# A change to a kernel

A Trainium2 kernel in Tile for eight cores. Each change is traced through the code before it is run; then its result is given, and at the end why.

## The reference

~~~python
import numpy as np
import jax
import jax.numpy as jnp
def _softmax(x, axis=-1):
    return jax.nn.softmax(x, axis=axis)
def _gelu(x):
    return jax.nn.gelu(x, approximate=True)
def _silu(x):
    return jax.nn.silu(x)
def _sigmoid(x):
    return jax.nn.sigmoid(x)
def _layernorm(x, axis=-1, eps=1e-05):
    m = jnp.mean(x, axis=axis, keepdims=True)
    v = jnp.var(x, axis=axis, keepdims=True)
    return (x - m) / jnp.sqrt(v + eps)
def _scatter_add(tgt, idx, src, axis=0):
    return tgt.at[idx].add(src)
def _segment_sum(src, seg, n):
    return jax.ops.segment_sum(src, seg, n)
kernel_name = 'mk_xattn_ffn_d1_seqx_r4_8bca31'
def setup_float32(seed: int=0):
    np.random.seed(seed)
    _w = jnp.asarray
    def _rec_inputs():
        import jax
        import jax.numpy as jnp
        _rk = jax.random.key(0)
        x = 7.22e-05 + 1 * jax.random.normal(jax.random.fold_in(_rk, 1), (8, 512, 256), jnp.float32)
        _lenS = 512 - jax.random.randint(jax.random.fold_in(_rk, 7), (8,), 0, max(1, 512 // 4) + 1, jnp.int32)
        _lenS2 = 1024 - jax.random.randint(jax.random.fold_in(_rk, 8), (8,), 0, max(1, 1024 // 4) + 1, jnp.int32)
        _ctx_1024P = jax.random.normal(jax.random.fold_in(_rk, 11), (8, 16, 256), jnp.float32)
        _ctx_1024c = jax.random.dirichlet(jax.random.fold_in(_rk, 511), 0.3 * jnp.ones((16,), jnp.float32), (8, 1024))
        _ctx_1024t = jnp.einsum('bsk,bkd->bsd', _ctx_1024c, _ctx_1024P)
        _ctx_1024t = _ctx_1024t * jax.lax.rsqrt(jnp.mean(jnp.square(_ctx_1024t)) + 1e-12) * 0.953939
        ctx_1024 = -5.15168e-05 + 0.999825 * (_ctx_1024t + 0.3 * jax.random.normal(jax.random.fold_in(_rk, 611), (8, 1024, 256), jnp.float32))
        return (x, ctx_1024)
    x, ctx_1024 = _rec_inputs()
    def _L0_xattn_setup():
        import jax, jax.numpy as jnp
        import numpy as np
        HEAD_DIM = 64
        D_MODEL = 256
        key = jax.random.key(0)
        ks = jax.random.split(key, 6)
        B, S_NEW, S_CACHE, D = (4, 512, 1536, D_MODEL)
        w_scale = 1.0 / np.sqrt(D)
        return {'hidden_states': jax.random.normal(ks[0], (B, S_NEW, D), dtype=jnp.float32), 'cached_key': jax.random.normal(ks[1], (B, S_CACHE, D), dtype=jnp.float32), 'cached_value': jax.random.normal(ks[2], (B, S_CACHE, D), dtype=jnp.float32), 'Wq': jax.random.normal(ks[3], (D, D), dtype=jnp.float32) * w_scale, 'bq': jnp.zeros((D,), dtype=jnp.float32), 'Wk': jax.random.normal(ks[4], (D, D), dtype=jnp.float32) * w_scale, 'bk': jnp.zeros((D,), dtype=jnp.float32), 'Wv': jax.random.normal(ks[5], (D, D), dtype=jnp.float32) * w_scale, 'bv': jnp.zeros((D,), dtype=jnp.float32)}
    _L0_xattn_all = _L0_xattn_setup()
    _L0_xattn_in = {k: v for k, v in _L0_xattn_all.items() if k in ('Wq', 'bq', 'Wk', 'bk', 'Wv', 'bv')}
    del _L0_xattn_all
    def _L0_ffn_setup():
        import jax, jax.numpy as jnp
        import numpy as np
        E, D, F = (8, 256, 1024)
        LN_EPS = 1e-05
        key = jax.random.key(0)
        k = jax.random.split(key, 8)
        x = jax.random.normal(k[0], (4, 512, D), jnp.float32)
        centroids = jax.random.normal(k[1], (E, D), jnp.float32) * 0.1
        ln_g = jnp.ones((E, D), jnp.float32)
        ln_b = jnp.zeros((E, D), jnp.float32)
        w1 = jax.random.normal(k[2], (E, F, D), jnp.float32) * (1.0 / np.sqrt(D))
        b1 = jnp.zeros((E, F), jnp.float32)
        w2 = jax.random.normal(k[3], (E, D, F), jnp.float32) * (1.0 / np.sqrt(F))
        b2 = jnp.zeros((E, D), jnp.float32)
        return {'input_features': x, 'centroids': centroids, 'ln_g': ln_g, 'ln_b': ln_b, 'w1': w1, 'b1': b1, 'w2': w2, 'b2': b2}
    _L0_ffn_all = _L0_ffn_setup()
    _L0_ffn_in = {k: v for k, v in _L0_ffn_all.items() if k in ('centroids', 'ln_g', 'ln_b', 'w1', 'b1', 'w2', 'b2')}
    del _L0_ffn_all
    return {'x': x, 'ctx_1024': ctx_1024, 'L0_xattn_Wq': _L0_xattn_in['Wq'], 'L0_xattn_bq': _L0_xattn_in['bq'], 'L0_xattn_Wk': _L0_xattn_in['Wk'], 'L0_xattn_bk': _L0_xattn_in['bk'], 'L0_xattn_Wv': _L0_xattn_in['Wv'], 'L0_xattn_bv': _L0_xattn_in['bv'], 'L0_ffn_centroids': _L0_ffn_in['centroids'], 'L0_ffn_ln_g': _L0_ffn_in['ln_g'], 'L0_ffn_ln_b': _L0_ffn_in['ln_b'], 'L0_ffn_w1': _L0_ffn_in['w1'], 'L0_ffn_b1': _L0_ffn_in['b1'], 'L0_ffn_w2': _L0_ffn_in['w2'], 'L0_ffn_b2': _L0_ffn_in['b2']}
def reference_float32(x, ctx_1024, L0_xattn_Wq, L0_xattn_bq, L0_xattn_Wk, L0_xattn_bk, L0_xattn_Wv, L0_xattn_bv, L0_ffn_centroids, L0_ffn_ln_g, L0_ffn_ln_b, L0_ffn_w1, L0_ffn_b1, L0_ffn_w2, L0_ffn_b2):
    import jax
    import jax.numpy as jnp
    def _L0_xattn_ref(hidden_states, cached_key, cached_value, Wq, bq, Wk, bk, Wv, bv):
        import jax, jax.numpy as jnp
        import numpy as np
        HEAD_DIM = 64
        D_MODEL = 256
        q = jnp.einsum('bsd,ed->bse', hidden_states, Wq) + bq
        new_k = jnp.einsum('bsd,ed->bse', hidden_states, Wk) + bk
        new_v = jnp.einsum('bsd,ed->bse', hidden_states, Wv) + bv
        k = jnp.concatenate([cached_key, new_k], axis=1)
        v = jnp.concatenate([cached_value, new_v], axis=1)
        scale = 1.0 / jnp.sqrt(jnp.asarray(HEAD_DIM, dtype=q.dtype))
        scores = jnp.einsum('bqd,bkd->bqk', q, k) * scale
        probs = jax.nn.softmax(scores, axis=-1)
        out = jnp.einsum('bqk,bkd->bqd', probs, v)
        return out
    def _L0_ffn_ref(input_features, centroids, ln_g, ln_b, w1, b1, w2, b2):
        import jax, jax.numpy as jnp
        import numpy as np
        E, D, F = (8, 256, 1024)
        LN_EPS = 1e-05
        x = input_features.reshape(-1, D)
        aff = jax.lax.stop_gradient(x) @ centroids.T
        assign = jnp.argmax(aff, axis=1)
        onehot = jax.nn.one_hot(assign, E, dtype=x.dtype)
        mu = jnp.mean(x, axis=-1, keepdims=True)
        var = jnp.mean((x - mu) ** 2, axis=-1, keepdims=True)
        xhat = (x - mu) * jax.lax.rsqrt(var + LN_EPS)
        xn = xhat[None, :, :] * ln_g[:, None, :] + ln_b[:, None, :]
        h = jax.nn.relu(jnp.einsum('etd,efd->etf', xn, w1) + b1[:, None, :])
        y = x[None, :, :] + jnp.einsum('etf,edf->etd', h, w2) + b2[:, None, :]
        alpha = jax.nn.sigmoid(x @ centroids.T)
        a = alpha.T[:, :, None]
        gated = a * y + (1.0 - a) * x[None, :, :]
        out = jnp.einsum('te,etd->td', onehot, gated)
        return out.reshape(input_features.shape)
    x = x + _L0_xattn_ref(_layernorm(x, axis=-1), ctx_1024, ctx_1024, L0_xattn_Wq, L0_xattn_bq, L0_xattn_Wk, L0_xattn_bk, L0_xattn_Wv, L0_xattn_bv)
    x = x + _L0_ffn_ref(_layernorm(x, axis=-1), L0_ffn_centroids, L0_ffn_ln_g, L0_ffn_ln_b, L0_ffn_w1, L0_ffn_b1, L0_ffn_w2, L0_ffn_b2)
    return x
_drawn_inputs = setup_float32
def setup_float32(seed=0):
    import zlib
    import numpy as np
    out = dict(_drawn_inputs(seed))
    spreads = {'L0_xattn_bq': (0.0, 0.1),
     'L0_xattn_bk': (0.0, 0.1),
     'L0_xattn_bv': (0.0, 0.1),
     'L0_ffn_ln_g': (1.0, 0.2),
     'L0_ffn_ln_b': (0.0, 0.285),
     'L0_ffn_b1': (0.0, 0.281),
     'L0_ffn_b2': (0.0, 0.1)}
    factors = {}
    for name, (base, spread) in spreads.items():
        noise = np.random.default_rng([zlib.crc32(name.encode()), seed]).standard_normal(out[name].shape)
        drawn = base * np.exp(spread * noise) if base else spread * noise
        out[name] = jnp.asarray(drawn.astype(out[name].dtype))
    for name, factor in factors.items():
        out[name] = (out[name] * factor).astype(out[name].dtype)
    return out
def setup_inputs():
    return {k: jnp.asarray(v).astype(jnp.bfloat16) for k, v in setup_float32(0).items()}
def reference(**inputs):
    out = reference_float32(**{k: v.astype(jnp.float32) for k, v in inputs.items()})
    return jax.tree.map(lambda v: v.astype(jnp.bfloat16), out)
~~~

## The kernel

This version passes the check below. Parts that the changes do not touch are left out, as marked.

~~~python
from contextlib import ExitStack
from concourse import bass, dve_ops, mybir
from concourse.libnrt import PhysicalAddress, get_dma_mask_from_physical, logical_to_physical_core_id
F32 = mybir.dt.float32
F16 = mybir.dt.float16
BF16 = mybir.dt.bfloat16
I32 = mybir.dt.int32
ALU = mybir.AluOpType
ACT = mybir.ActivationFunctionType
AX = mybir.AxisListType
ET = mybir.EngineType
EPS = 1e-5
# ... lines 13 to 18 stand in the diff
        "x": (("core_a", "core_b", "hbm"), None, None),
        "ctx_1024": (("core_a", "core_b", "hbm"), None, None),
    }
def kernel(tc, ins, outs):
    nc = tc.nc
# ... lines 24 to 27 left out
    with (
        tc.sbuf_pool(name="consts", bufs=1) as cp,
        tc.sbuf_pool(name="weights", bufs=1) as wp,
        tc.sbuf_pool(name="acts", bufs=1) as ap_,
        tc.sbuf_pool(name="work", bufs=2) as kp,
        tc.manual_schedule(engines={ET.PE, ET.Activation, ET.DVE, ET.Pool}),
    ):
        pp = stack.enter_context(tc.psum_pool(name="psum", bufs=1))
        psum = pp.tile([128, 8, 512], F32, name="psum")
        turn = {"swap": 0, "up": 0, "down": 0}
        def view(ap, shape, dtype):
            n = 1
            for d in shape:
                n *= d
            if dtype is not F32:
                ap = ap.bitcast(dtype)
            ap = ap[:, 0:n]
# ... lines 45 to 50 stand in the diff
            return view(psum[:, 6 + t, :], shape, dtype)
# ... lines 52 to 58 stand in the diff
            turn["down"] += 1
            return psum[:, 4 + t, :]
        x_sb = ap_.tile([128, 4, 256], BF16, name="x_sb")
        xv = x_d.rearrange("b (p i) d -> p (b i) d", i=4)
        for h in range(2):
            nc.sync.dma_start(out=x_sb[:, 2 * h:2 * h + 2, :], in_=xv[:, 2 * h:2 * h + 2, :])
        wT = {n: wp.tile([128, 2, 256], BF16, name=f"w{n}T") for n in ("q", "k", "v")}
        ctxT = ap_.tile([128, 2, 1024], BF16, name="ctxT")
        v_ctx = ap_.tile([128, 8, 260], BF16, name="v_ctx")
# ... lines 68 to 74 left out
        bqk = cp.tile([4, 128], BF16, name="bqk")
        bv = cp.tile([128, 256], BF16, name="bv")
        w1T, w2T = [], []
        for e in range(0, 8, 2):
            a = wp.tile([128, 2, 2048], BF16, name=f"w1T{e}")
            nc.sync.dma_start_transpose(out=a[:], in_=ins["L0_ffn_w1"][e:e + 2].rearrange("e f d -> (e f) d"))
            b = wp.tile([128, 8, 512], BF16, name=f"w2T{e}")
# ... lines 82 to 86 left out
        ones = cp.tile([128, 128], F16, name="ones")
        nc.vector.memset(ones[:], 1.0)
        warm = cp.tile([128, 512], F16, name="warm")
        nc.vector.memset(warm[:], 0.0)
        ident = cp.tile([128, 128], F16, name="ident")
        nc.gpsimd.affine_select(out=ident[:], in_=ones[:], compare_op=ALU.is_equal, fill=0.0,
# ... lines 93 to 95 left out
        nc.gpsimd.dma_start(out=bv[:], in_=ins["L0_xattn_bv"].rearrange("(o d) -> o d", o=1).to_broadcast([128, 256]))
        cA = cp.tile([128, 2], F32, name="cA")
        nc.vector.memset(cA[:, 0:1], 1.0)
        nc.vector.memset(cA[:, 1:2], 1.0 + EPS)
        cB = cp.tile([128, 2], F32, name="cB")
        nc.vector.memset(cB[:, 0:1], EPS)
        nc.vector.memset(cB[:, 1:2], EPS * EPS)
        junk = cp.tile([128, 2], F32, name="junk")
        nc.scalar.activation(out=junk[:], in_=cA[:], func=ACT.Sqrt)
        one8 = cp.tile([128, 1], F32, name="one8")
        nc.vector.memset(one8[:], 1.0)
        mhalf = cp.tile([128, 4], F32, name="mhalf")
        nc.vector.memset(mhalf[:], -0.5)
        v_new = ap_.tile([128, 4, 260], F16, name="v_new")
        nc.vector.memset(v_ctx[:, :, 256:257], 1.0)
        nc.vector.memset(v_new[:, :, 256:257], 1.0)
        identb = cp.tile([128, 128], BF16, name="identb")
# ... lines 113 to 119 stand in the diff
        rstd = cp.tile([128, 4], F32, name="rstd1")
        xn = ap_.tile([128, 4, 256], F16, name="xn")
        xnT = ap_.tile([128, 2, 512], F16, name="xnT")
        def xn_stats(i):
            nc.vector.bn_stats(out=st[:, i, :], in_=x_sb[:, i, :])
        def xn_aggr(i):
            nc.vector.bn_aggr(out=mv[:, i, :], in_=st[:, i, :])
        def xn_rstd(g):
            nc.scalar.activation(out=rstd[:, 2 * g:2 * g + 2], in_=mv[:, 2 * g:2 * g + 2, 1], func=ACT.Sqrt,
                                 bias=cB[:, 0:1])
        def xn_rec(g):
            nc.vector.reciprocal(out=rstd[:, 2 * g:2 * g + 2], in_=rstd[:, 2 * g:2 * g + 2])
        def xn_norm(i):
            nc.vector.tensor_scalar(out=xn[:, i, :], in0=x_sb[:, i, :], scalar1=mv[:, i, 0:1],
                                    scalar2=rstd[:, i:i + 1], op0=ALU.subtract, op1=ALU.mult)
        def xn_tr(g):
            pt = swap((2, 256), F16)
            for j in range(2):
                for k in range(2):
                    nc.tensor.transpose(pt[:, k, j * 128:(j + 1) * 128], xn[:, 2 * g + j, k * 128:(k + 1) * 128],
                                        ident[:])
# ... lines 141 to 171 left out
        def proj(nm, dst, bo, c0, n, banks, engs):
# ... lines 173 to 176 left out
            for ke in range(2):
                ps = banks[ke]
# ... lines 179 to 182 left out
                else:
                    sb = 4 if nm == "q" else 2
                    nc.scalar.activation(out=dst[:, ke, c0:c0 + n], in_=ps[:, 0:n], func=ACT.Identity,
                                         bias=bqkT[:, sb + ke:sb + ke + 1], scale=0.125 if nm == "q" else 1.0)
        proj("q", qT, 0, 0, 256, (bank(0), bank(1)), (nc.vector, nc.scalar))
        proj("k", kT, 2, 0, 512, (bank(5), bank(3)), (nc.vector, nc.scalar))
        nc.scalar.activation(out=junk[:], in_=cA[:], func=ACT.Exp)
        def v_proj(g):
            ps = swap((2, 256))
            for j in range(2):
                i = 2 * g + j
                for kd in range(2):
                    nc.tensor.matmul(ps[:, j, :], xnT[:, kd, i * 128:(i + 1) * 128], wT["v"][:, kd, :],
                                     start=kd == 0, stop=kd == 1)
            nc.vector.tensor_tensor(out=v_new[:, 2 * g:2 * g + 2, 0:256], in0=ps,
                                    in1=bv[:].rearrange("p (o d) -> p o d", o=1).to_broadcast([128, 2, 256]),
                                    op=ALU.add)
        for nm, r0, r1 in (("centroids", 112, 128), ("b1", 0, 64), ("b2", 64, 80), ("ln_g", 80, 96), ("ln_b", 96, 112)):
            nc.gpsimd.dma_start(out=stage[r0:r1, :], in_=ins[f"L0_ffn_{nm}"].rearrange("e (t p) -> (e t) p", p=128))
        par = cp.tile([128, 128], F32, name="par")
        cT = cp.tile([128, 2, 2, 8], F16, name="cT")
        b1T = lambda e, t: par[:, e * 8 + t:e * 8 + t + 1]
        b2T = lambda e, t: par[:, 64 + e * 2 + t:65 + e * 2 + t]
        gT = lambda e, t: par[:, 80 + e * 2 + t:81 + e * 2 + t]
        bT = lambda e, t: par[:, 96 + e * 2 + t:97 + e * 2 + t]
        upper = cp.tile([128, 128], F16, name="upper")
# ... lines 209 to 215 stand in the diff
                                    base=0, pattern=[[1, 128]], channel_multiplier=-1)
# ... lines 217 to 223 stand in the diff
        def late_params_a():
            pst = bank(1, (128,), BF16)
            nc.tensor.transpose(pst, stage[:], identb[:])
            nc.vector.tensor_copy(out=par[:], in_=pst)
            nc.vector.tensor_copy(out=c16[:], in_=par[:, 112:128].rearrange("p (e t) -> p t e", t=2))
        def late_params_b():
            cen = par[:, 112:128].rearrange("p (e t) -> p t e", t=2)
            cc_ = cp.tile([128, 2, 8], F32, name="cc_")
            pc = bank(2, (8,))
            for k in range(2):
                nc.tensor.matmul(pc, ones[:], c16[:, k, :], start=k == 0, stop=k == 1)
            for k in range(2):
                nc.vector.scalar_tensor_tensor(out=cc_[:, k, :], in0=pc, scalar=-1.0 / 256, in1=cen[:, k, :],
                                               op0=ALU.mult, op1=ALU.add)
            nc.vector.tensor_copy(out=cT[:, 0, :, :], in_=cc_[:])
            nc.vector.tensor_tensor(out=cT[:, 1, :, :], in0=cc_[:], in1=cT[:, 0, :, :], op=ALU.subtract)
        S, P, NM, M3, PT, X1, H_, HT, XH, C, PA, MI = ({} for _ in range(12))
        M2 = ap_.tile([128, NT, 2], F32, name="M2")
        R2 = ap_.tile([128, NT, 2], F32, name="R2")
        oh = ap_.tile([128, NT, 8], F16, name="oh")
        ohc = ap_.tile([128, NT, 8], F16, name="ohc")
        mxs = ap_.tile([128, NT, 8], F32, name="mxs")
        def Smm(i, j):
            if i >= NT:
                return
            ps = bank((4, 5, 2, 3, 0, 1, 4, 5, 3, 0, 1, 4)[3 * i + j])
            for k in range(2):
                rhs = ctxT[:, k, j * 512:(j + 1) * 512] if j < 2 else kT[:, k, :]
                nc.tensor.matmul(ps, qT[:, k, i * 128:(i + 1) * 128], rhs, start=k == 0, stop=k == 1)
            S[i, j] = ps
        def Smax(i, j):
            if i >= NT:
                return
            if j == 0:
                M3[i] = kp.tile([128, 3], F32, name="m3", bufs=3)
            nc.vector.tensor_reduce(out=M3[i][:, j:j + 1], in_=S[i, j], axis=AX.X, op=ALU.max)
            if j == 2:
                NM[i] = kp.tile([128, 1], F32, name="nmax", bufs=3)
                nc.vector.tensor_reduce(out=NM[i][:], in_=M3[i][:], axis=AX.X, op=ALU.max, negate=True)
        def Pexp(i):
            if i >= NT:
                return
            for j in range(3):
                P[i, j] = kp.tile([128, 512], F16, name=f"P{j}")
                nc.scalar.activation(out=P[i, j][:], in_=S[i, j], func=ACT.Exp, bias=NM[i][:])
        def PTr(i, j, b=None):
            pt = swap((4, 128), F16) if b is None else bank(b, (4, 128), F16)
# ... lines 271 to 277 stand in the diff
        PO = {}
        def PV(i, between={}):
            po = bank((2, 2, 5, 3)[i])
            for c in range(12):
                rhs = v_ctx[:, c, 0:257] if c < 8 else v_new[:, c - 8, 0:257]
                if c in between:
                    between[c]()
                nc.tensor.matmul(po[:, 0:257], PT[i, c // 4][:, c % 4, :], rhs, start=c == 0, stop=c == 11)
            PO[i] = po
        def ln_a(i):
            po = PO[i]
            rec = kp.tile([128, 1], F32, name="rec")
            nc.vector.reciprocal(out=rec[:], in_=po[:, 256:257])
            X1[i] = ap_.tile([128, 256], F16, name=f"x1_{i}")
            nc.vector.scalar_tensor_tensor(out=X1[i][:], in0=po[:, 0:256], scalar=rec[:], in1=x_sb[:, i, :],
                                           op0=ALU.mult, op1=ALU.add)
        S6 = {}
        def ln_b(i, step=None):
            if step in (None, 0):
                S6[i] = kp.tile([128, 6], F32, name="s6")
                nc.vector.bn_stats(out=S6[i][:], in_=X1[i][:])
            if step in (None, 1):
                nc.vector.bn_aggr(out=M2[:, i, :], in_=S6[i][:])
        def ln_c(i):
            nc.vector.scalar_tensor_tensor(out=R2[:, i, :], in0=cA[:], scalar=M2[:, i, 1:2], in1=cB[:],
                                           op0=ALU.mult, op1=ALU.add)
            nc.gpsimd.tensor_tensor(out=R2[:, i, :], in0=R2[:, i, :], in1=mhalf[:, 0:2], op=ALU.pow)
        def ln_d(i):
            XH[i] = ap_.tile([128, 256], F16, name=f"xh{i}")
            nc.vector.tensor_scalar(out=XH[i][:], in0=X1[i][:], scalar1=M2[:, i, 0:1], scalar2=R2[:, i, 1:2],
                                    op0=ALU.subtract, op1=ALU.mult)
        def ln_e(i):
            cs = kp.tile([128, 2], F32, name="cs")
            nc.gpsimd.tensor_tensor(out=cs[:, 0:1], in0=R2[:, i, 0:1], in1=one8[:], op=ALU.add)
            nc.gpsimd.tensor_tensor(out=cs[:, 1:2], in0=R2[:, i, 0:1], in1=M2[:, i, 0:1], op=ALU.mult)
            C[i] = ap_.tile([128, 256], F32, name=f"C{i}")
# ... lines 314 to 320 stand in the diff
            if i < 1:
                nc.scalar.copy(out=HT[i][:], in_=pt)
# ... lines 323 to 329 stand in the diff
        def route(i, step):
            if i < 0:
                return
            if step == 0:
                nc.vector.max(out=mxs[:, i, :], in_=PA[i])
            elif step == 1:
                MI[i] = kp.tile([128, 8], mybir.dt.uint32, name="mi")
                nc.vector.max_index(out=MI[i][:], in_max=mxs[:, i, :], in_values=PA[i])
            else:
# ... lines 339 to 353 stand in the diff
            Smax(0, j)
        late_params_a()
        proj("q", qT, 0, 256, 256, (swap(), swap()), (nc.scalar, nc.scalar))
        Pexp(0)
        Smm(1, 0)
# ... lines 359 to 366 left out
        for i in range(2):
# ... lines 368 to 372 left out
            if p >= 0:
                xTr(p)
                ln_b(p)
            Smm(i + 2, 1)
            Smax(i + 2, 1)
            if p >= 0:
                ln_c(p)
            PTr(i, 2)
            if p >= 0:
                aff(p)
            Pexp(i + 1)
            PV(i, {10: (lambda: Smm(i + 2, 2))})
            if p >= 0:
                for s in range(3):
                    route(p, s)
                ln_d(p)
                ln_e(p)
# ... lines 390 to 392 left out
        PTr(2, 0)
        Pexp(3)
        PTr(2, 1)
        PTr(2, 2, 3)
        PV(2)
# ... lines 398 to 404 stand in the diff
        PTr(3, 1)
# ... lines 406 to 598 stand in the diff
                                logical_to_physical_core_id(arm.logical + r, arm.node_id_4, trn_type="TRN2"), dst
                            ).bit_count()
                            for r in range(r0, r1)
                        )
                        cc.wait_inc(cc.sems[2 * a + r0 // 4], total, acquire=[ev[:, r0:r1, a, :]])
                        nc.sync.dma_start(out=ov[:, r0:r1, a, :], in_=ev[:, r0:r1, a, :])
        stack.close()
~~~

## The check

Each version is built for the chip and then run in the instruction-level simulator with its race detector on. The run must end, and the outputs must be finite and agree with the reference within bounds. A version can fail by a data race, a semaphore race, a deadlock, NaN or inf, wrong values, a read of memory that it has not written, or a refusal by the build. The simulator fills memory that was never written with NaN and refuses most reads of bytes that still belong to an earlier tile. Tile gives a tile its slot at its first write; tiles of one tag take their slots in the order in which the code first writes them, while other ready work may be reordered; a deadlock over slots is found when the kernel is built. The race detector takes semaphore waits and drains, with what follows from them, as order. Queue order serves between TensorE's matmuls and transposes, except in the row-tile case below; on another engine it does not order a compute instruction's write after an earlier compute instruction's read, whatever the distance. It also counts as data races, when nothing orders them, two engines on one PSUM bank and 32-partition quadrant, reads included; two matmuls from different row tiles of one tiling mode into one bank and quadrant; and two Pool instructions in which different Q7 cores both read or both write the same 16 partitions, the cores being counted from each operand's start partition. A wait on an engine's compute instruction covers its earlier compute instructions. Most reads of SBUF or PSUM bytes last written under another tensor's name are refused, padding included.

## Change 1, to the kernel above

~~~diff
--- before.py
+++ after.py
@@ -13,6 +13,7 @@
 FMAX = 3.4028234e38
 NT = 4
 NS = NT * 128
+PHASES = ((0, 1, 2), (3,))
 WARM = 10
 def input_shard_spec():
     return {
@@ -45,6 +46,8 @@
             return ap.rearrange("p (a b) -> p a b", b=shape[1]) if len(shape) == 2 else ap
         def bank(b, shape=(512,), dtype=F32):
             return view(psum[:, b, :], shape, dtype)
+        def at(b, shape, dtype=F32):
+            return bank(b, shape, dtype) if isinstance(b, int) else view(b, shape, dtype)
         def swap(shape=(512,), dtype=F32):
             t = turn["swap"] % 2
             turn["swap"] += 1
@@ -52,7 +55,7 @@
         def up_banks():
             t = turn["up"] % 3
             turn["up"] += 1
-            b = (0, 2, 6)[t]
+            b = (0, 6, 2)[t]
             return psum[:, b:b + 2, :]
         def down_bank():
             t = turn["down"] % 2
@@ -113,7 +116,7 @@
         nc.vector.tensor_copy(out=identb[:], in_=ident[:])
         def dummy(n, w=512):
             for _ in range(n):
-                nc.tensor.matmul(psum[:, 2, 0:w], ones[:], warm[:, 0:w], start=True, stop=True)
+                nc.tensor.matmul(psum[:, 0, 0:w], ones[:], warm[:, 0:w], start=True, stop=True)
         dummy(WARM)
         st = kp.tile([128, 4, 6], F32, name="st1")
         mv = cp.tile([128, 4, 2], F32, name="mv1")
@@ -209,7 +212,8 @@
         io = cp.tile([128, 512], I32, name="io")
         iof = cp.tile([128, 512], F16, name="iof")
         io8 = cp.tile([128, 8], mybir.dt.uint32, name="io8")
-        xs = ap_.tile([128, 2, 2 * NS], F16, name="xs")
+        width = [128 * len(p) for p in PHASES]
+        xs = [ap_.tile([128, 2, 2 * w], F16, name=f"xs{w}") for w in width]
         yes = [ap_.tile([128, 2, NS], F16, name=f"ye{j}") for j in range(2)]
         def late_consts():
             nc.gpsimd.affine_select(out=upper[:], in_=ones[:], compare_op=ALU.is_gt, fill=0.0,
@@ -217,7 +221,8 @@
             nc.gpsimd.iota(io[:], pattern=[[1, 512]], base=0, channel_multiplier=0)
             nc.gpsimd.tensor_copy(out=iof[:], in_=io[:])
             nc.gpsimd.iota(io8[:], pattern=[[1, 8]], base=0, channel_multiplier=0)
-            nc.gpsimd.memset(xs[:, :, NS:2 * NS], 0.0)
+            for x, w in zip(xs, width):
+                nc.gpsimd.memset(x[:, :, w:2 * w], 0.0)
             for j in range(2):
                 nc.gpsimd.memset(yes[j][:], 0.0)
         c16 = cp.tile([128, 2, 8], F16, name="c16")
@@ -271,7 +276,7 @@
             for c in range(4):
                 nc.tensor.transpose(pt[:, c, :], P[i, j][:, c * 128:(c + 1) * 128], ident[:])
             PT[i, j] = kp.tile([128, 4, 128], F16, name=f"PT{j}")
-            if (i, j) in ((2, 1), (2, 2), (3, 2)):
+            if (i, j) in ((2, 1), (2, 2)):
                 nc.vector.tensor_copy(out=PT[i, j][:], in_=pt)
             else:
                 nc.scalar.copy(out=PT[i, j][:], in_=pt)
@@ -314,7 +319,7 @@
             nc.gpsimd.tensor_scalar(out=C[i][:], in0=X1[i][:], scalar1=cs[:, 0:1], scalar2=cs[:, 1:2],
                                     op0=ALU.mult, op1=ALU.subtract)
         def xTr(i, b=None):
-            pt = swap((2, 128), F16) if b is None else bank(b, (2, 128), F16)
+            pt = swap((2, 128), F16) if b is None else at(b, (2, 128), F16)
             for k in range(2):
                 nc.tensor.transpose(pt[:, k, :], X1[i][:, k * 128:(k + 1) * 128], ident[:])
             HT[i] = kp.tile([128, 2, 128], F16, name="hT")
@@ -323,7 +328,7 @@
             else:
                 nc.vector.tensor_copy(out=HT[i][:], in_=pt)
         def aff(i, b=None):
-            pa = swap((8,)) if b is None else bank(b, (8,))
+            pa = swap((8,)) if b is None else at(b, (8,))
             for n in range(4):
                 nc.tensor.matmul(pa, HT[i][:, n % 2, :], cT[:, n // 2, n % 2, :], start=n == 0, stop=n == 3)
             PA[i] = pa
@@ -339,15 +344,49 @@
                 m = MI[i][:, 0:1].to_broadcast([128, 8])
                 nc.vector.tensor_tensor(out=ohc[:, i, :], in0=io8[:], in1=m, op=ALU.is_gt)
                 nc.vector.tensor_tensor(out=oh[:, i, :], in0=io8[:], in1=m, op=ALU.is_equal)
-        def ranks(a):
-            def bc(t, n):
-                return t[:, a:a + 1, :].to_broadcast([128, n, 8])
+        pr, sl, ri, slot, Pm, pss, cnt, offs = ({} for _ in range(8))
+        def ranks(ph, out):
+            pr[ph] = out
+            m = len(PHASES[ph])
+            nc.tensor.matmul(out.rearrange("p a e -> p (a e)"), ones[:], warm[:, 0:(m + 2) * 8], start=True, stop=False)
+            for a, i in enumerate(PHASES[ph]):
+                def bc(t, n):
+                    return t[:, i:i + 1, :].to_broadcast([128, n, 8])
+                nc.tensor.matmul(out[:, 0:m + 1, :], ones[:], bc(ohc, m + 1), start=False, stop=False)
+                nc.tensor.matmul(out[:, a + 2:m + 2, :], ones[:], bc(oh, m - a), start=False, stop=False)
+                nc.tensor.matmul(out[:, a + 1, :], upper[:], oh[:, i, :], start=False, stop=a == m - 1)
+        def slots(ph, step):
+            t = PHASES[ph]
+            m = len(t)
+            if step == 0:
+                sl[ph] = kp.tile([128, m, 8], F32, name=f"sl{ph}")
+                nc.vector.tensor_tensor(out=sl[ph][:], in0=pr[ph][:, 1:m + 1, :], in1=oh[:, t[0]:t[0] + m, :], op=ALU.mult)
+                ri[ph] = kp.tile([1, 16], I32, name=f"ri{ph}")
+                nc.vector.tensor_scalar(out=ri[ph][:, 0:8], in0=pr[ph][0:1, m + 1, :], scalar1=1.0, scalar2=None,
+                                        op0=ALU.max)
+            elif step == 1:
+                slot[ph] = kp.tile([128, m], F32, name=f"slot{ph}")
+                nc.vector.tensor_reduce(out=slot[ph][:], in_=sl[ph][:], axis=AX.X, op=ALU.add)
+                nc.vector.tensor_copy(out=ri[ph][:, 8:16], in_=pr[ph][0:1, 0, :])
+        def onehot(ph, a):
             if a == 0:
-                nc.tensor.matmul(pr[:].rearrange("p a e -> p (a e)"), ones[:], warm[:, 0:(NT + 2) * 8],
-                                 start=True, stop=False)
-            nc.tensor.matmul(pr[:, 0:NT + 1, :], ones[:], bc(ohc, NT + 1), start=False, stop=False)
-            nc.tensor.matmul(pr[:, a + 2:NT + 2, :], ones[:], bc(oh, NT - a), start=False, stop=False)
-            nc.tensor.matmul(pr[:, a + 1, :], upper[:], oh[:, a, :], start=False, stop=a == NT - 1)
+                Pm[ph] = kp.tile([128, len(PHASES[ph]), width[ph]], F16, name=f"Pm{ph}")
+            nc.vector.tensor_scalar(out=Pm[ph][:, a, :], in0=iof[:, 0:width[ph]], scalar1=slot[ph][:, a:a + 1],
+                                    scalar2=None, op0=ALU.is_equal)
+        def sort(ph, out, order):
+            pss[ph] = out
+            m = len(PHASES[ph])
+            for a, k in order:
+                nc.tensor.matmul(out[k], XH[PHASES[ph][a]][:, k * 128:(k + 1) * 128], Pm[ph][:, a, :],
+                                 start=a == 0, stop=a == m - 1)
+        why = "counts and offsets of a sort of the tokens of a phase are in range by construction"
+        def load_counts(ph, c_engines, o_engines):
+            _, cnt[ph] = nc.values_load_multi_w_load_instructions(
+                ri[ph][0:1, 0:8], engines=c_engines,
+                min_val=1, max_val=width[ph], skip_runtime_bounds_check_because=why)
+            _, offs[ph] = nc.values_load_multi_w_load_instructions(
+                ri[ph][0:1, 8:16], engines=o_engines,
+                min_val=0, max_val=width[ph], skip_runtime_bounds_check_because=why)
         late_consts()
         for j in range(3):
             Smm(0, j)
@@ -398,7 +437,6 @@
         ln_a(1)
         ln_b(1)
         ln_c(1)
-        ln_e(1)
         ln_a(2)
         xTr(1, 0)
         PTr(3, 0)
@@ -406,193 +444,249 @@
         PTr(3, 2, 4)
         xTr(2, 1)
         aff(1, 0)
+        route(1, 0)
+        ln_b(2, 0)
+        route(1, 1)
+        ln_b(2, 1)
+        route(1, 2)
+        ln_c(2)
+        PV(3, {3: (lambda: aff(2, 1))})
+        route(2, 0)
         ln_d(1)
-        for s in range(3):
-            route(1, s)
-        PV(3, {6: (lambda: aff(2, 1))})
-        for s in range(3):
-            route(2, s)
+        route(2, 1)
+        route(2, 2)
+        dummy(1)
+        ranks(0, bank(2, (5, 8)))
+        dummy(3)
+        ln_d(2)
+        slots(0, 0)
+        slots(0, 1)
+        for a in range(3):
+            onehot(0, a)
+        ln_e(1)
+        ln_e(2)
+        PTm = kp.tile([128, 3, 3, 128], F16, name="PTm")
+        nc.sync.dma_start_transpose(out=PTm[:].rearrange("p a b t -> p (a b) t"),
+                                    in_=Pm[0][:].rearrange("p a s -> p (a s)"))
+        sort(0, [psum[:, 4 + k, 0:width[0]] for k in range(2)], ((0, 0), (1, 0), (0, 1), (2, 0), (1, 1), (2, 1)))
+        load_counts(0, [ET.PE, ET.Activation, ET.DVE], [ET.DVE, ET.Pool])
         ln_a(3)
-        pr = bank(0, (NT + 2, 8))
-        ln_b(2, 0)
-        ranks(0)
-        ranks(1)
-        ranks(2)
-        dummy(1)
-        xTr(3)
-        ln_b(3, 0)
-        dummy(1)
-        aff(3)
-        route(3, 0)
-        ln_b(2, 1)
-        route(3, 1)
-        ln_b(3, 1)
-        route(3, 2)
-        ln_c(2)
-        ln_c(3)
-        dummy(3)
-        ranks(3)
-        dummy(3)
-        T = range(NT)
-        sl = kp.tile([128, NT, 8], F32, name="sl")
-        nc.vector.tensor_tensor(out=sl[:], in0=pr[:, 1:NT + 1, :], in1=oh[:], op=ALU.mult)
-        ri = kp.tile([1, 16], I32, name="ri")
-        nc.vector.tensor_scalar(out=ri[:, 0:8], in0=pr[0:1, NT + 1, :], scalar1=1.0, scalar2=None, op0=ALU.max)
-        slot = kp.tile([128, NT], F32, name="slot")
-        nc.vector.tensor_reduce(out=slot[:], in_=sl[:], axis=AX.X, op=ALU.add)
-        nc.vector.tensor_copy(out=ri[:, 8:16], in_=pr[0:1, 0, :])
-        Pm = kp.tile([128, NT, NS], F16, name="Pm")
-        for a in T:
-            nc.vector.tensor_scalar(out=Pm[:, a, :], in0=iof[:], scalar1=slot[:, a:a + 1],
-                                    scalar2=None, op0=ALU.is_equal)
-            if a == 1:
-                ln_d(2)
-            if a == 2:
-                ln_d(3)
-                ln_e(2)
-                ln_e(3)
-        PTm = kp.tile([128, NT, NT, 128], F16, name="PTm")
-        nc.sync.dma_start_transpose(out=PTm[:].rearrange("p a b t -> p (a b) t"), in_=Pm[:].rearrange("p a s -> p (a s)"))
-        pss = [psum[:, 4 + k, :] for k in range(2)]
-        for n, (a, k) in enumerate(((0, 0), (1, 0), (0, 1), (2, 0), (1, 1), (3, 0), (2, 1), (3, 1))):
-            nc.tensor.matmul(pss[k][:], XH[a][:, k * 128:(k + 1) * 128], Pm[:, a, :],
-                             start=a == 0, stop=a == NT - 1)
-        al = cp.tile([128, NT], F32, name="al")
-        nc.vector.tensor_tensor(out=al[:], in0=mxs[:, :, 0], in1=R2[:, :, 0], op=ALU.mult)
-        nc.scalar.activation(out=al[:], in_=al[:], func=ACT.Exp, scale=-1.0)
-        why = "counts and offsets of a 512-slot sort are in range by construction"
-        cnt, offs = [], []
-        def load_counts():
-            nonlocal cnt, offs
-            _, cnt = nc.values_load_multi_w_load_instructions(
-                ri[0:1, 0:8], engines=[ET.PE, ET.Activation, ET.DVE],
-                min_val=1, max_val=NS, skip_runtime_bounds_check_because=why)
-            _, offs = nc.values_load_multi_w_load_instructions(
-                ri[0:1, 8:16], engines=[ET.DVE, ET.Pool],
-                min_val=0, max_val=NS, skip_runtime_bounds_check_because=why)
-        load_counts()
-        nc.vector.tensor_scalar(out=al[:], in0=al[:], scalar1=1.0, scalar2=None, op0=ALU.add)
-        nc.vector.reciprocal(out=al[:], in_=al[:])
         engs = {ET.PE: nc.tensor, ET.Activation: nc.scalar, ET.DVE: nc.vector}
         shapes = {}
-        def shp(et, e, kind=0):
-            if (et, e, kind) not in shapes:
-                sr = engs[et].shape_register(e + 8 * kind)
-                dims = ([(1, cnt[e])], [(1, cnt[e]), (512, 2)], [(0, cnt[e]), (1, 2)])[kind]
+        def shp(et, it, kind=0):
+            ph, e = it
+            if (et, it, kind) not in shapes:
+                c = cnt[ph][e]
+                if et is not ET.DVE:
+                    n = e + 8 * ph
+                elif kind == 0:
+                    n = 31
+                else:
+                    n = e + 8 * (kind - 1) + 16 * ph
+                dims = ([(1, c)], [(1, c), ((512, 2), (128, 4))[ph]], [(0, c), (1, (2, 4)[ph])])[kind]
+                sr = engs[et].shape_register(n)
                 engs[et].move_shape([sr], [dims])
-                shapes[(et, e, kind)] = sr
-            return shapes[(et, e, kind)]
-        X = {0: kp.tile([128, 2, NS], BF16, name="xe", bufs=3)}
-        sr = shp(ET.Activation, 0)
-        nc.scalar.activation(out=X[0][:, 0, :].shape_from_register(sr), in_=pss[0].shape_from_register(sr),
+                shapes[et, it, kind] = sr
+            return shapes[et, it, kind]
+        items = [(0, e) for e in range(6)] + [(1, e) for e in range(4)] + [(0, 6), (0, 7)] + [(1, e) for e in range(4, 8)]
+        X, H, PS, UP = {}, {}, {}, {}
+        ys = [kp.tile([128, 2, 2 * w], F16, name=f"ys{w}") for w in width]
+        def xtile(it):
+            if it not in X:
+                X[it] = kp.tile([128, 2, width[it[0]]], BF16, name=f"xe{it[0]}", bufs=3)
+            return X[it]
+        it = items[0]
+        sr = shp(ET.Activation, it)
+        nc.scalar.activation(out=xtile(it)[:, 0, :].shape_from_register(sr), in_=pss[0][0].shape_from_register(sr),
                              func=ACT.Identity, bias=bT(0, 0), scale=gT(0, 0))
-        nc.scalar.copy(out=xs[:, 0, 0:NS], in_=pss[0][:])
-        sr = shp(ET.DVE, 0)
-        nc.vector.tensor_scalar(out=X[0][:, 1, :].shape_from_register(sr), in0=pss[1].shape_from_register(sr),
+        nc.scalar.copy(out=xs[0][:, 0, 0:width[0]], in_=pss[0][0])
+        sr = shp(ET.DVE, it)
+        nc.vector.tensor_scalar(out=X[it][:, 1, :].shape_from_register(sr), in0=pss[0][1].shape_from_register(sr),
                                 scalar1=gT(0, 1), scalar2=bT(0, 1), op0=ALU.mult, op1=ALU.add)
-        nc.scalar.copy(out=xs[:, 1, 0:NS], in_=pss[1][:])
-        ys = kp.tile([128, 2, 2 * NS], F16, name="ysT")
-        H, PS = {}, {}
-        def xsel(e, k):
-            if e > 7:
+        nc.scalar.copy(out=xs[0][:, 1, 0:width[0]], in_=pss[0][1])
+        def xsel(n, k):
+            if n >= len(items):
                 return
-            if e not in X:
-                X[e] = kp.tile([128, 2, NS], BF16, name="xe", bufs=3)
-            nc.vector.tensor_scalar(out=X[e][:, k, :], in0=xs[:, k, bass.ds(offs[e], NS)],
+            ph, e = items[n]
+            nc.vector.tensor_scalar(out=xtile(items[n])[:, k, :], in0=xs[ph][:, k, bass.ds(offs[ph][e], width[ph])],
                                     scalar1=gT(e, k), scalar2=bT(e, k), op0=ALU.mult, op1=ALU.add)
-        def up(e, q):
-            if e > 7:
-                return
+        def relu_dve(it, f0, n, ps):
+            ph, e = it
+            w = ps.shape[2]
+            b1 = par[:, e * 8 + f0:e * 8 + f0 + n].rearrange("p (j o) -> p j o", o=1).to_broadcast([128, n, w])
+            nc.vector.custom_op(
+                dve_ops.TENSOR_ADD_SAT, out=H[it][:, f0:f0 + n, :].shape_from_register(shp(ET.DVE, it, 1)),
+                in0=ps.shape_from_register(shp(ET.DVE, it, 1)),
+                in1=b1.shape_from_register(shp(ET.DVE, it, 2)), s0=FMAX, s1=0.0)
+        def up(it, q):
+            ph, e = it
+            srp = shp(ET.PE, it)
+            if ph == 0:
+                f0, n = (0, 4, 2, 6)[q], 2
+                ps = up_banks()
+            else:
+                if q % 2:
+                    return
+                f0, n = 2 * q, 4
+                if q == 0:
+                    UP[it] = up_banks()
+                ps = UP[it][:, q // 2, :].rearrange("p (j s) -> p j s", j=4)
             if q == 0:
-                H[e] = kp.tile([128, 8, NS], BF16, name="He")
-            srp = shp(ET.PE, e)
-            f0 = (0, 4, 2, 6)[q]
-            ps = up_banks()
-            for j in range(2):
+                H[it] = kp.tile([128, 8, (NS, 128)[ph]], BF16, name=f"He{ph}", bufs=2 + ph)
+            for j in range(n):
                 for k in range(2):
-                    nc.tensor.matmul(ps[:, j, :].shape_from_register(srp), w1T[e][:, k, (f0 + j) * 128:(f0 + j + 1) * 128],
-                                     X[e][:, k, :].shape_from_register(srp), start=k == 0, stop=k == 1)
-            if f0 < 4 and (e < 6 or f0 == 0):
-                sr = shp(ET.Activation, e)
+                    nc.tensor.matmul(ps[:, j, 0:width[ph]].shape_from_register(srp),
+                                     w1T[e][:, k, (f0 + j) * 128:(f0 + j + 1) * 128],
+                                     X[it][:, k, :].shape_from_register(srp), start=k == 0, stop=k == 1)
+            if ph == 0 and f0 < 4:
+                sr = shp(ET.Activation, it)
                 for j in range(2):
-                    nc.scalar.activation(out=H[e][:, f0 + j, :].shape_from_register(sr),
-                                         in_=ps[:, j, :].shape_from_register(sr), func=ACT.Relu, bias=b1T(e, f0 + j))
-            else:
-                b1 = par[:, e * 8 + f0:e * 8 + f0 + 2].rearrange("p (j o) -> p j o", o=1).to_broadcast([128, 2, NS])
-                nc.vector.custom_op(
-                    dve_ops.TENSOR_ADD_SAT, out=H[e][:, f0:f0 + 2, :].shape_from_register(shp(ET.DVE, e, 1)),
-                    in0=ps[:].shape_from_register(shp(ET.DVE, e, 1)),
-                    in1=b1.shape_from_register(shp(ET.DVE, e, 2)), s0=FMAX, s1=0.0)
-        def down(e, n):
-            if e < 0:
-                return
-            ye = yes[e % 2]
-            srp, sr = shp(ET.PE, e), shp(ET.Activation, e)
-            k = n // 2
-            if n % 2 == 0:
-                PS[e, k] = down_bank()
-            ps = PS[e, k]
-            for f in range(4 * (n % 2), 4 * (n % 2) + 4):
-                nc.tensor.matmul(ps[:].shape_from_register(srp), w2T[e][:, f, k * 128:(k + 1) * 128],
-                                 H[e][:, f, :].shape_from_register(srp), start=f == 0, stop=f == 7)
-            if n % 2 == 1:
-                nc.scalar.activation(out=ye[:, k, :].shape_from_register(sr),
-                                     in_=ps[:].shape_from_register(sr), func=ACT.Identity,
-                                     bias=b2T(e, k))
-                if k == 1 and e < 5:
-                    nc.gpsimd.tensor_copy(out=ys[:, :, bass.ds(offs[e], NS)], in_=ye[:])
+                    nc.scalar.activation(out=H[it][:, f0 + j, 0:width[0]].shape_from_register(sr),
+                                         in_=ps[:, j, 0:width[0]].shape_from_register(sr), func=ACT.Relu,
+                                         bias=b1T(e, f0 + j))
+            else:
+                relu_dve(it, f0, n, ps)
+        def down(it, q):
+            ph, e = it
+            srp = shp(ET.PE, it)
+            w = width[ph]
+            if ph == 0:
+                k, fs = q // 2, range(4 * (q % 2), 4 * (q % 2) + 4)
+                if q % 2 == 0:
+                    PS[it, k] = down_bank()[:, 0:w]
+            else:
+                if q % 2 == 0:
+                    return
+                k, fs = q // 2, range(8)
+                if k == 0 or it == items[-1]:
+                    b = down_bank()
+                PS[it, k] = b[:, k * w:(k + 1) * w] if k == 0 or it == items[-1] else PS[it, "b"][:, k * w:(k + 1) * w]
+                if k == 0:
+                    PS[it, "b"] = b
+            for f in fs:
+                nc.tensor.matmul(PS[it, k].shape_from_register(srp), w2T[e][:, f, k * 128:(k + 1) * 128],
+                                 H[it][:, f, 0:w].shape_from_register(srp), start=f == 0, stop=f == 7)
+            if ph == 0 and q % 2 == 1:
+                ye, sr = yes[e % 2], shp(ET.Activation, it)
+                nc.scalar.activation(out=ye[:, k, 0:w].shape_from_register(sr), in_=PS[it, k].shape_from_register(sr),
+                                     func=ACT.Identity, bias=b2T(e, k))
+                if k == 1 and e < 6:
+                    nc.gpsimd.tensor_copy(out=ys[0][:, :, bass.ds(offs[0][e], w)], in_=ye[:, :, 0:w])
+                elif k == 1:
+                    for n in range(2):
+                        nc.vector.tensor_copy(out=ys[0][:, n, bass.ds(offs[0][e], w)], in_=ye[:, n, 0:w])
+            elif ph == 1:
+                for n in ([k] if it == items[-1] else [0, 1] if k else []):
+                    nc.scalar.activation(out=ys[1][:, n, bass.ds(offs[1][e], w)], in_=PS[it, n],
+                                         func=ACT.Identity, bias=b2T(e, n))
+        al = cp.tile([128, NT], F32, name="al")
+        PT3 = kp.tile([128, 128], F16, name="PT3")
+        held = {}
+        def pair(name):
+            held[name] = up_banks()
+            return held[name]
+        def st_x():
+            pair("x")
+            xTr(3, held["x"][:, 0, :])
+        def st_sort():
+            b = pair("s")
+            ps = view(b[:, 0, :], (2, 128), F32)
+            sort(1, [ps[:, k, :] for k in range(2)], ((0, 0), (0, 1)))
+            nc.vector.tensor_copy(out=xs[1][:, :, 0:128], in_=ps)
+            pt = view(b[:, 1, :], (128,), F16)
+            nc.tensor.transpose(pt, Pm[1][:, 0, :], ident[:])
+            nc.scalar.copy(out=PT3[:], in_=pt)
+        def st_gate(n):
+            if n == 0:
+                nc.vector.tensor_tensor(out=al[:], in0=mxs[:, :, 0], in1=R2[:, :, 0], op=ALU.mult)
+                nc.scalar.activation(out=al[:], in_=al[:], func=ACT.Exp, scale=-1.0)
+            else:
+                nc.vector.tensor_scalar(out=al[:], in0=al[:], scalar1=1.0, scalar2=None, op0=ALU.add)
+                nc.vector.reciprocal(out=al[:], in_=al[:])
+        steps = [
+            lambda: st_x(),
+            lambda: ln_b(3, 0),
+            lambda: aff(3, held["x"][:, 1, :]),
+            lambda: route(3, 0),
+            lambda: (route(3, 1), ln_b(3, 1)),
+            lambda: (route(3, 2), ln_c(3)),
+            lambda: ranks(1, view(pair("r")[:, 0, :], (3, 8), F32)),
+            lambda: slots(1, 0),
+            lambda: slots(1, 1),
+            lambda: (onehot(1, 0), ln_d(3)),
+            lambda: ln_e(3),
+            lambda: st_sort(),
+            lambda: load_counts(1, [ET.PE, ET.DVE], [ET.DVE, ET.Activation]),
+            lambda: st_gate(0),
+            lambda: st_gate(1),
+        ]
+        yn = kp.tile([128, NT, 256], F16, name="yn")
+        z = [ap_.tile([128, 256], BF16, name=f"z{a}") for a in range(NT)]
+        def rows(ph, b, pt, eng):
+            for k in range(2):
+                nc.tensor.transpose(pt[:, k * 128:(k + 1) * 128], ys[ph][:, k, b * 128:(b + 1) * 128], ident[:])
+            dst = yn[:, b if ph == 0 else 3, :]
+            if eng is nc.scalar:
+                eng.copy(out=dst, in_=pt)
+            else:
+                eng.tensor_copy(out=dst, in_=pt)
+        def st_rows():
+            p = pair("y0")
+            rows(0, 0, view(p[:, 0, :], (256,), F16), nc.vector)
+            rows(0, 1, view(p[:, 1, :], (256,), F16), nc.scalar)
+            rows(0, 2, view(pair("y1")[:, 0, :], (256,), F16), nc.vector)
+        def unsort(a, ps):
+            for b in range(3 if a < 3 else 1):
+                nc.tensor.matmul(ps[:, 0:256], PTm[:, a, b, :] if a < 3 else PT3[:], yn[:, b if a < 3 else 3, :],
+                                 start=b == 0, stop=b == 2 or a == 3)
+            nc.vector.scalar_tensor_tensor(out=z[a][:], in0=ps[:, 0:256], scalar=al[:, a:a + 1], in1=C[a][:],
+                                           op0=ALU.mult, op1=ALU.add)
+        finish = [
+            lambda: st_rows(),
+            lambda: unsort(0, pair("z0")[:, 0, :]),
+            lambda: unsort(1, held["z0"][:, 1, :]),
+            lambda: unsort(2, pair("z1")[:, 0, :]),
+        ]
         xsel(1, 0)
-        for e in range(9):
+        last = items.index((0, 7))
+        for n in range(len(items) + 1):
             for q in range(4):
-                up(e, q)
-                down(e - 1, q)
-                if e == 0 and q == 1:
-                    xsel(1, 1)
-                if q == (1 if e else 2):
-                    xsel(e + 2, 0)
-                if q == 3:
-                    xsel(e + 2, 1)
-                    if e - 1 >= 5:
-                        for n in range(2):
-                            nc.vector.tensor_copy(out=ys[:, n, bass.ds(offs[e - 1], NS)], in_=yes[(e - 1) % 2][:, n, :])
-            if e == 6:
+                if n < len(items):
+                    up(items[n], q)
+                if n:
+                    down(items[n - 1], q)
+                if n == 0:
+                    if q:
+                        xsel((1, 2, 2)[q - 1], (1, 0, 1)[q - 1])
+                elif q % 2:
+                    xsel(n + 2, q // 2)
+                if n and steps:
+                    steps.pop(0)()
+                if n > last + 1 and finish:
+                    finish.pop(0)()
+            if n == 6:
                 ev = ap_.tile([128, 8, NT, 256], BF16, name="every")
                 cc = stack.enter_context(tc.collective(replica_groups=[list(range(8))], shared_outs=[ev[:]], sems=2 * NT))
-        warmup = bank(0)
-        for _ in range(3):
-            nc.tensor.matmul(warmup[:], ones[:], warm[:], start=True, stop=True)
-        yn = kp.tile([128, NT, 256], F16, name="yn")
-        for b in T:
-            pt = bank(b, (256,), F16)
-            for k in range(2):
-                nc.tensor.transpose(pt[:, k * 128:(k + 1) * 128], ys[:, k, b * 128:(b + 1) * 128], ident[:])
-            if b % 2 == 0:
-                nc.vector.tensor_copy(out=yn[:, b, :], in_=pt)
-            else:
-                nc.scalar.copy(out=yn[:, b, :], in_=pt)
-        z = [ap_.tile([128, 256], BF16, name=f"z{a}") for a in T]
-        for a in T:
-            ps = bank((6, 7, 4, 5)[a])
-            for b in T:
-                nc.tensor.matmul(ps[:, 0:256], PTm[:, a, b, :], yn[:, b, :],
-                                 start=b == 0, stop=b == NT - 1)
-            nc.vector.scalar_tensor_tensor(out=z[a][:], in0=ps[:, 0:256], scalar=al[:, a:a + 1], in1=C[a][:],
-                                           op0=ALU.mult, op1=ALU.add)
+        rows(1, 0, bank(0, (256,), F16), nc.vector)
+        unsort(3, bank(1))
         ov = out.rearrange("b (p i) d -> p b i d", i=4)
         for arm in tc.SwitchCoreId([ET.Pool, ET.SP], n=256):
             rank = arm.logical % 8
-            mask_of = {}
             dst = logical_to_physical_core_id(arm.logical - rank, arm.node_id_4, trn_type="TRN2")
             if rank:
                 pa = PhysicalAddress.from_phys(dst)
-                for a in T:
+                for a in range(NT):
                     cc.remote_dma(ev[:, rank, a, :], z[a][:], remote_sem=cc.sems[2 * a + rank // 4], pid=pa.pnc,
                                   routing_id=arm.pa.rid, dma_engine_mask=get_dma_mask_from_physical(arm.pa.phys, dst))
             else:
-                for a in T:
+                def own(a):
                     nc.sync.dma_start(out=ov[:, 0, a, :], in_=z[a][:])
+                for a in range(3):
+                    own(a)
                 cc.wait_entry_barrier(synchronizes=[ev[:]])
-                for a in T:
+                for a in range(NT):
+                    if a == 3:
+                        own(3)
                     for r0, r1 in ((1, 4), (4, 8)):
                         total = sum(
                             get_dma_mask_from_physical(
~~~

### Trace

1. The diff, in order.
 - `PHASES = ((0, 1, 2), (3,))` gives widths 384 and 128.
 - `at()` accepts a bank number or an AP.
 - `up_banks` now rotates pairs 0-1, 6-7, 2-3. `dummy` moves to bank 0.
 - `xs` becomes two tiles, each with its zeroed tail. The `PTr(3, 2)` copy moves to ScalarE.
 - `xTr` and `aff` use `at`.
 - `ranks`, `slots`, `onehot`, `sort` and `load_counts` take a phase.
 - Phase 0 is routed right after `PV(3, ...)`. Phase 1 goes into `steps`, popped once per quarter of the expert loop.
 - `items` lists 16 (phase, expert) pairs. `up`, `down`, `xsel` and `shp` are rewritten, with tags `xe0/xe1`, `He0/He1`, `ys384/ys128`.
 - `finish` unsorts phase 0 inside the loop, with PSUM pairs held through `pair(name)`. The output for tile 3 comes last.

2. Space. `xs` stays at 4096 bytes per partition: 3072 + 1024. `ys` and `xe` also keep their totals. `He1` adds 3 × 2048 = 6144. `Pm` goes from 2 × 4096 to 2 × (2304 + 256), saving 3072. `PTm` goes from 2 × 4096 to 2 × 2304, saving 3584. `PT3` adds 512. The net is zero apart from small tiles, so the sum needs no more.

3. Phase ranks. For m = 3, `out` is (5, 8). The zero matmul covers 40 columns with `start=True`, and all others accumulate. Rows 0..3 get `ohc`, rows a+2..4 get `oh`, and row a+1 gets the triangular rank. Row 0 is the offsets and row 4 the totals. For m = 1 the rows are 0..2. `slots` reads rows 1..m, m+1 and 0, which matches. One opening start per bank agrees with what the Trainium skill's PSUM page states: a start clears the written bits of the whole bank in the quadrants that it writes.

4. Sort. Phase 0 uses banks 4 and 5, 384 columns each. Its order opens each bank at a = 0 and closes it at a = 2, with nothing else in those banks meanwhile. Phase 1 puts both k in one bank, but each k is a single matmul with start and stop. The second start clears bits, not finished data. Closed.

5. Shape registers. DVE kinds 1 and 2 use `e + 8*(kind-1) + 16*ph`, up to 7 + 8 + 16 = 31. Kind 0 also uses 31. Does that collide? Kind 0 is made once, for items[0], and its one use precedes the loop. (1, 7) of kind 2 is moved in at n = 15 on the same queue. Nothing uses the older shape after that. PE uses 0..15 and Activation 0..7.

6. Engine values. Phase 1 counts are loaded for PE and DVE, offsets for DVE and Activation. Phase 1 `up` uses PE and DVE shapes, `xsel` uses DVE, and `down` writes `ys[1]` from Activation. Each engine has its values. `load_counts(1)` is popped at n = 4, q = 0; the first `xsel(6, 0)` is at n = 4, q = 1. Closed.

7. Stale columns. Phase 1 `down` fills only count columns but Activation reads all 128. Banks 4 and 5 hold earlier finite data under the one `psum` name: `sort(0)` wrote columns 0..383. The garbage lands after `offs[e] + count` in `ys[1]` and is overwritten by the next expert, since e ascends 0..7. The last tail lies at 128 and above, which `rows` does not read.

8. Slots. `He0` has two slots, with up(n) and down(n-1) live. `He1` has three. `xe0` and `xe1` have three each, and writers run at most two items ahead. No cycle appears.

9. Lifetime of held pairs, with the turn counter. Phase 0 `up` calls `up_banks()` in every quarter; `pair` calls it too. At n = 0, turns 0..3 go out. At n = 1, q = 0, `up` takes turn 4 (pair 6-7). Then `st_x` takes turn 5, so `held["x"]` is banks 2-3. `xTr(3)` writes bank 2 and DVE copies it to `HT[3]` at once. That part is done.

10. Is bank 3 kept until `route` has read it? `aff(3, held["x"][:, 1, :])` is the third step, popped at n = 1, q = 2. It writes columns 0..7 of bank 3 and sets `PA[3]` to that view. Turns meanwhile: q = 1 is turn 6 (0-1), q = 2 is turn 7 (6-7), q = 3 is turn 8, and 8 % 3 = 2, so banks 2-3 again.

11. Within a quarter the code runs `up(items[n], q)` first and `steps.pop(0)()` last. At n = 1, q = 3, `up((0, 1), 3)` therefore writes `ps[:, j, 0:384]` through the count register: j = 0 in bank 2, j = 1 in bank 3, from column 0, with `start=k == 0`. Only afterwards does `route(3, 0)` run `nc.vector.max(out=mxs[:, i, :], in_=PA[i])`. `route(3, 1)` reads `PA[3]` again at n = 2, q = 0. Columns 0..7 then hold hidden pre-activations of expert 1, as far as its count reaches; a count of 8 or more covers all eight. The conclusion does not depend on the starting turn: the third `up` after `pair` always returns to the same pair.

12. Could dependency tracking protect the bank? It keeps program order: `aff` write, `up` overwrite, then `max` read. All accesses use the same tile `psum`, so no slot release or foreign name is involved. The order is enforced, and the wrong bytes are read in order.

13. The effect. Tile 3's maximum and argmax come from partitions that are hidden units, not tokens. Its 128 rows are sent to arbitrary experts and `al[:, 3]` is wrong. Counts and offsets still describe a valid permutation, so nothing goes out of bounds and values stay finite.

14. The other pairs. "r" is taken at n = 2, q = 2 and last read at n = 3, q = 0, after two later `up` calls, so it survives. "s" is consumed in one step. "z0" reuses the pair of item 13's `UP`; `unsort(0)` comes after the q = 0 relu has read the pair's first bank, and `unsort(1)` after the q = 2 relu. Those stand.

15. Forecast: the run should build and finish with ordered accesses. A quarter of the tokens should be routed and gated from overwritten affinities, giving finite values outside the bounds. The fault is fixed by program order, so it occurs on every schedule.

Verdict before the run: it gives wrong values (chance of passing: 4 in 100).

### Result

The version gave wrong values.

~~~text
AssertionError: relative error 1.993848e-01 > 2e-2
assert 0.19938483791686537 < 0.02
~~~

## Trying a fix

Steps 10 and 11 found it: `PA[3]` in bank 3 is overwritten by the third `up` after the pair was taken, before `route(3, 0)` reads it. Misrouting tile 3 gives the relative error 1.993848e-01, above 2e-2. A repair can give `aff` a pair taken in its own step.

~~~diff
--- before.py
+++ after.py
@@ -607,5 +607,5 @@
             lambda: st_x(),
             lambda: ln_b(3, 0),
-            lambda: aff(3, held["x"][:, 1, :]),
+            lambda: aff(3, pair("a")[:, 0, :]),
             lambda: route(3, 0),
             lambda: (route(3, 1), ln_b(3, 1)),
~~~

The new pair is turn 8, banks 2-3. The next `up` calls take turns 9 and 10, so `route(3, 0)` and `route(3, 1)` read before turn 11 returns. The pair "r" becomes banks 6-7 and is still read after only two later `up` calls. All later turns shift by one with their distances unchanged, and no space is added. The remaining risk is a second value fault that the wrong routing hid. Chance of passing: 90 in 100.

The patched version passed the check.

The pass confirms that a pair taken in the step of `aff` outlives both reads by `route`; the patched version was not run on a chip. The patch cures the fault and gives up nothing that the change set out to do: routing tile 3 still runs inside the expert loop. It costs one more turn of `up_banks`. The printed code shows no other held pair that needs mending. A pair taken in the step of `aff` is one repair and not the only possible one: any bank that no call rewrites before `route(3, 1)` has read it would serve.

## Why change 1 failed

The rule is program order: a read of a PSUM bank sees the last write issued before it, and Tile keeps that order under the one name `psum`. It does not know that `PA[3]` is still wanted when `up_banks` hands the pair out again. Before the change `aff(3)` took its bank from `swap`, and routing ended before the expert loop made its first `up_banks` call. The order is fixed by the code, so a chip would read the overwritten bank too; not run.

The trace in hindsight. Steps 9 to 11 decided it and hold: turn 5 gives banks 2-3, turn 8 gives them again, and `up` precedes the pop in a quarter. Step 1 is loose where it has phase 0 routed right after `PV(3, ...)`: `route(1, ...)` comes before it, and of the `route` calls of phase 0 only `route(2, ...)` follows, then `ranks(0, ...)` and the rest of the sort. The wrong values fit step 12, since neither the build nor the detector raised anything. The pass of the patched version, one line altered, fits the closing of the shape registers in step 5 and of the other pairs in step 14, and no second fault showed.

To carry over. When a result is parked in a buffer from a rotating allocator, count every call to that allocator between taking the buffer and the last read, in the order in which the loop body issues them. With three pairs the third call hands out the same pair, and a write through it before the last read destroys the result.
